# A change to a kernel

A Trainium2 kernel in raw Bass. Each change is traced through the code before it is run; then its result is given, and at the end why.

## The inputs

From the reference program:

~~~python
kernel_name = 'mk_xattn_ffn_d1_seqx_r8_2d0b1d'
~~~

The reference program's inputs, by name, type and shape:

~~~text
x: float32 [64, 64, 256]
ctx_2048: float32 [64, 64, 256]
_lenS2: int32 [64]
L0_xattn_w_q: float32 [256, 256]
L0_xattn_b_q: float32 [256]
L0_xattn_w_k: float32 [256, 256]
L0_xattn_b_k: float32 [256]
L0_xattn_w_v: float32 [256, 256]
L0_xattn_b_v: float32 [256]
L0_xattn_w_k_img: float32 [256, 256]
L0_xattn_b_k_img: float32 [256]
L0_xattn_w_v_img: float32 [256, 256]
L0_xattn_b_v_img: float32 [256]
L0_xattn_w_o: float32 [256, 256]
L0_xattn_b_o: float32 [256]
L0_xattn_g_q: float32 [256]
L0_xattn_g_k: float32 [256]
L0_xattn_g_k_img: float32 [256]
L0_ffn_gate_w: float32 [32, 256]
L0_ffn_Rg: float32 [128, 256]
L0_ffn_Ru: float32 [128, 256]
L0_ffn_Rd: float32 [128, 176]
L0_ffn_Ug: float32 [32, 128, 128]
L0_ffn_Cg: float32 [32, 176, 128]
L0_ffn_Uu: float32 [32, 128, 128]
L0_ffn_Cu: float32 [32, 176, 128]
L0_ffn_Ud: float32 [32, 128, 128]
L0_ffn_Cd: float32 [32, 256, 128]
L0_ffn_s_Rg: float32 [128, 256]
L0_ffn_s_Ug: float32 [128, 128]
L0_ffn_s_Cg: float32 [352, 128]
L0_ffn_s_Ru: float32 [128, 256]
L0_ffn_s_Uu: float32 [128, 128]
L0_ffn_s_Cu: float32 [352, 128]
L0_ffn_s_Rd: float32 [128, 352]
L0_ffn_s_Ud: float32 [128, 128]
L0_ffn_s_Cd: float32 [256, 128]
~~~

## The kernel

This version passes the check below. Parts that the changes do not touch are left out, as marked.

~~~python
from contextlib import ExitStack
import numpy as np
import concourse.bass as bass
from concourse import mybir
F32 = mybir.dt.float32
BF16 = mybir.dt.bfloat16
I32 = mybir.dt.int32
U32 = mybir.dt.uint32
ALU = mybir.AluOpType
ACT = mybir.ActivationFunctionType
AX = mybir.AxisListType
P = 128
BATCH, SEQ, DIM = 64, 64, 256
TOKENS = BATCH * SEQ
TILES = TOKENS // P
CH = DIM // P
HEADS, HD = 16, 16
PAIRS = HEADS // 2
GROUPS, GH = 2, 4
EXPERTS, TOPK = 32, 4
# ... lines 21 to 26 stand in the diff
SPAD = SCH * P
CAP = TOKENS + P
ETILES = (TOKENS * TOPK + EXPERTS * (P - 1)) // P + 1
DUMP = EXPERTS * CAP
FULL = TOKENS * TOPK // P
SPARE = ETILES - FULL
LN_EPS, RMS_EPS = 1e-5, 1e-6
ROW = DIM + 1
RAW = 2 * (RANK + INNER) + RANK + DIM
def live(i, n):
    return not isinstance(i, int) or 0 <= i < n
def past(i, k):
    return not isinstance(i, int) or i >= k
# ... lines 40 to 53 left out
def build(nc, a):
    ctx = ExitStack()
    with ctx:
        def sb(name, shape, dt=F32):
            return ctx.enter_context(nc.sbuf_tensor(name, shape, dt))
        def ps(name, shape):
            return ctx.enter_context(nc.psum_tensor(name, shape, F32))
# ... lines 61 to 68 left out
        ident = sb("ident", [P, P])
        tri = sb("tri", [P, P])
        ones = sb("ones", [P, P])
        tri_h = sb("tri_h", [P, P], BF16)
        ones_h = sb("ones_h", [P, P], BF16)
        headmask = sb("headmask", [P, GH])
        eiota = sb("eiota", [P, EXPERTS])
        ebase = sb("ebase", [P, EXPERTS])
        mhalf = sb("mhalf", [P, 2])
        wq = sb("wq", [P, CH, DIM])
        wkv = sb("wkv", [P, CH, 2 * DIM])
        wo = sb("wo", [P, CH, DIM])
        bq = sb("bq", [P, DIM])
        bk = sb("bk", [P, DIM])
        bo = sb("bo", [P, DIM])
        bv = sb("bv", [P, CH])
        gq = sb("gq", [P, CH])
# ... lines 86 to 92 stand in the diff
        down_w = sb("down_w", [P, EXPERTS, DIM])
        sup_w = sb("sup_w", [P, 2, SPAD])
        sdown_w = sb("sdown_w", [P, DIM])
# ... lines 96 to 108 stand in the diff
        def entries(engine, part, first, count, top, why):
            src = part[0:1, first:first + count] if isinstance(first, int) else part[0:1, bass.ds(first, count)]
            return nc.values_load_multi_w_load_instructions(
                src, engines=[engine], min_val=0, max_val=top, skip_runtime_bounds_check_because=why)[1]
        with ExitStack() as cx:
            def asb(name, shape, dt=F32):
                return cx.enter_context(nc.sbuf_tensor(name, shape, dt))
            def asem(name):
                return cx.enter_context(nc.semaphore(name))
            assert EXPERTS == TILES
            raw = asb("raw", [P, 2, RAW])
            o_ug, o_cg, o_uu, o_cu = 0, RANK, RANK + INNER, 2 * RANK + INNER
            o_ud, o_cd = 2 * (RANK + INNER), 2 * (RANK + INNER) + RANK
            sraw = asb("sraw", [P, 3 * RANK + 2 * SHARED + DIM])
            s_ug, s_cg, s_uu, s_cu = 0, RANK, RANK + SHARED, 2 * RANK + SHARED
            s_ud, s_cd = 2 * (RANK + SHARED), 2 * (RANK + SHARED) + RANK
# ... lines 125 to 167 left out
            free = asb("free", [P, EXPERTS])
# ... lines 169 to 172 left out
            s_ps = bank03[:, 0:GROUPS, :]
            kv_ps = bank03[:, 2, :]
            qkt_ps = bank03[:, 3, :].rearrange("p (c t) -> p c t", c=2 * CH)
            y_ps = bank4[:, DIM:2 * DIM]
            pt_ps = bank4[:, :].rearrange("p (c t) -> p c t", c=4)
            r_ps = bank5[:, 480:480 + EXPERTS]
            c_ps = bank5[:, 448:448 + EXPERTS]
            o_ps = bank5[:, 0:PAIRS * 2 * (HD + 1)].rearrange("p (g r d) -> p g r d", g=PAIRS, r=2)
            x2t_ps = bank6[:, 0:DIM]
            rgl_ps = bank6[:, 0:DIM + EXPERTS]
            xnt_ps = bank7[:, 0:DIM].rearrange("p (c t) -> p c t", c=CH)
            q_ps = bank7[:, 0:DIM]
            up_ps = bank7[:, 0:2 * INNER]
            down_ps = bank6[:, 0:DIM]
            ld_x, ld_ctx, ld_xres, v2_in, st_x1, st_x2t, sc_out = (
                [asem(f"{n}{k}") for k in range(2)]
                for n in ("ld_x", "ld_ctx", "ld_xres", "v2_in", "st_x1", "st_x2t", "sc_out"))
            ld_raw = [asem(f"ld_raw{k}") for k in range(2)]
            down_psum, down_kept, up_psum, up_kept = (asem(n) for n in ("down_psum", "down_kept", "up_psum", "up_kept"))
            st_fill = asem("st_fill")
            rows_done = asem("rows_done")
            ld_first, ld_next, ld_then, ld_shared = (
                asem(n) for n in ("ld_first", "ld_next", "ld_then", "ld_shared"))
# ... lines 196 to 201 stand in the diff
            xnt_psum, xnt_done, q_psum, kv_psum = (asem(n) for n in ("xnt_psum", "xnt_done", "q_psum", "kv_psum"))
            qb_done, kb_done, v_done, ssq_done, msq_done, rqk_done, kn_done = (
                asem(n) for n in ("qb_done", "kb_done", "v_done", "ssq_done", "msq_done", "rqk_done", "kn_done"))
            qkt_psum, ktm_done, s_psum, smax_done, ssub_done, prob_done = (
                asem(n) for n in ("qkt_psum", "ktm_done", "s_psum", "smax_done", "ssub_done", "prob_done"))
            pt_psum, pt0_done, pt1_done, o_psum, rsum_done, on_done, ot_psum, ot_done, y_psum, xrb_done, x1_done = (
                asem(n) for n in ("pt_psum", "pt0_done", "pt1_done", "o_psum", "rsum_done", "on_done", "ot_psum", "ot_done",
                                  "y_psum", "xrb_done", "x1_done"))
            ln2_st, ln2_mv, ln2_ve, ln2_rstd, xn2_done, x2t_psum, x2t_done = (
                asem(n) for n in ("ln2_st", "ln2_mv", "ln2_ve", "ln2_rstd", "xn2_done", "x2t_psum", "x2t_done"))
            rgu_psum, rgu_done, top_done, ntop_done, topi_done, topif_done, gexp_done, wden_done = (
                asem(n) for n in ("rgu_psum", "rgu_done", "top_done", "ntop_done", "topi_done",
                                  "topif_done", "gexp_done", "wden_done"))
            chosen_done, member_done, r_psum, rowof_done, picked_done, slotf_done, sloti_done, free_done = (
                asem(n) for n in ("chosen_done", "member_done", "r_psum", "rowof_done", "picked_done",
# ... lines 217 to 237 left out
            ld_no, found_done, found_psum = (asem(n) for n in ("ld_no", "found_done", "found_psum"))
            chain = asem("chain")
            def at_step(s, n):
                return isinstance(s, int) and s == n
            with nc.Block() as block:
                @block.sync
                def _(sp):
                    def constants(loads, done):
                        for tile, name in loads:
                            src = a[name].broadcast_to([P, DIM]) if name in ("bq", "bk", "bo") else a[name]
                            sp.dma_start(tile[:], src).then_inc(done, 16)
                    def body(s, ph):
                        i, b = s, ph % 2
                        if live(i, TILES):
                            if past(i, 2):
# ... lines 253 to 256 left out
                        if live(i, TILES):
                            if past(i, 2):
                                sp.wait_ge(kv_psum, i - 1)
                            src = ctx_t[i] if isinstance(i, int) else \
                                ctx_t[bass.ds(i, 1), :, :, :].rearrange("t p c k -> (t p) c k")
                            sp.dma_start(ctxt[:, b, :, :], src).then_inc(ld_ctx[b], 16)
# ... lines 263 to 265 left out
                        if live(i, TILES):
                            if past(i, 2):
# ... lines 268 to 274 left out
                        if live(i, TILES):
                            sp.wait_ge(v_done, i + 1)
                            if past(i, 2):
                                sp.wait_ge(o_psum, i - 1)
                            for n in range(2):
                                for r in range(2):
                                    sp.dma_start(v2[SEQ * r:SEQ * (r + 1), b, n, r, :, :],
                                                 v17[SEQ * n:SEQ * (n + 1), b, r, :, :]).then_inc(v2_in[b], 16)
                        i, b = s - 4, ph % 2
                        if live(i, TILES):
                            sp.wait_ge(x2t_done, i + 1)
                            sp.dma_start(at(xn2t_d, i), xn2t[:, b, :, :].rearrange("p c t -> p (c t)"))\
                                .then_inc(st_x2t[b], 16)
                        e, b = s, ph % 2
                        if live(e, EXPERTS):
                            if past(e, 2):
                                sp.wait_ge(up_psum, e - 1)
# ... lines 292 to 297 stand in the diff
                            sp.dma_start(srd_w[:, 0:2, :], a["srd"][0:2 * P].rearrange("(c p) r -> p c r", p=P))\
                                .then_inc(ld_shared, 16)
                            sp.dma_start(srd_w[0:SLAST, 2, :], a["srd"][2 * P:SHARED]).then_inc(ld_shared, 16)
                        if isinstance(s, int) and TILES <= s < TILES + 4:
                            n = SPARE * P // 4
                            k = s - TILES
                            sp.dma_start(xs_d[DUMP + k * n:DUMP + (k + 1) * n, :], a["spare"][k * n:(k + 1) * n])\
                                .then_inc(st_fill, 16)
# ... lines 306 to 311 stand in the diff
                        sp.wait_ge(st_x2t[k], 16 * TILES // 2)
                @block.tensor
                def _(pe):
                    def rank(s, ph):
                        i, b = s - 5, (ph - 5) % 2
                        if not live(i, TILES):
                            return
                        if live(s - 3, TILES):
                            pe.wait_ge(on_done, s - 2)
                        pe.wait_ge(member_done, i + 1)
                        nc.tensor.matmul(r_ps, tri_h[:, :], member[:, b, :], start=True, stop=True)
                        nc.tensor.matmul(c_ps, ones_h[:, :], member[:, b, :], start=True, stop=True).then_inc(r_psum, 1)
                    def p_turn(s, ph, r):
# ... lines 325 to 327 left out
                        if r == 0:
                            pe.wait_ge(prob_done, i + 1)
                            if past(i, 1):
# ... lines 331 to 333 left out
                        for k in range(4):
                            blk = 4 * r + k
                            m = nc.tensor.transpose(pt_ps[:, k, :], prob[:, b, blk, :], ident[:, :])
# ... lines 337 to 353 left out
                    def x_turn(s, ph):
# ... lines 355 to 360 left out
                        for c in range(CH):
                            m = nc.tensor.transpose(xnt_ps[:, c, :], xn1[:, b, c * P:(c + 1) * P], ident[:, :])
# ... lines 363 to 371 left out
                    def kv_in(s, ph):
# ... lines 373 to 377 left out
                        if past(i, 1):
# ... lines 379 to 384 left out
                    def qk_turn(s, ph):
# ... lines 386 to 390 left out
                        for c in range(CH):
                            nc.tensor.transpose(qkt_ps[:, c, :], qb[:, b, c * P:(c + 1) * P], ident[:, :])
                        for c in range(CH):
                            m = nc.tensor.transpose(qkt_ps[:, CH + c, :], kb[:, b, c * P:(c + 1) * P], ident[:, :])
                        m.then_inc(qkt_psum, 1)
                    def scores_ready(s, ph):
# ... lines 397 to 400 left out
                        if past(i, 1):
                            pe.wait_ge(ssub_done, i)
                    def scores(s, ph):
# ... lines 404 to 406 left out
                        for c in range(CH):
                            for n in range(2):
                                for g in range(GROUPS):
                                    feats = slice(64 * g, 64 * (g + 1))
# ... lines 411 to 414 left out
                    def x2_turn(s, ph):
# ... lines 416 to 419 left out
                        if past(i, 1):
# ... lines 421 to 423 left out
                        for c in range(CH):
                            m = nc.tensor.transpose(x2t_ps[:, c * P:(c + 1) * P], xn2[:, b, c * P:(c + 1) * P], ident[:, :])
# ... lines 426 to 434 left out
                    def o_turn(s, ph):
# ... lines 436 to 439 left out
                        for c in range(CH):
                            m = nc.tensor.transpose(pt_ps[:, c, :], on[:, b, c * P:(c + 1) * P], ident[:, :])
                        m.then_inc(ot_psum, 1)
                    def project(s, ph):
# ... lines 444 to 447 left out
                        for c in range(CH):
                            m = nc.tensor.matmul(y_ps, ot[:, b, c, :], wo[:, c, :], start=(c == 0), stop=(c == CH - 1))
                        m.then_inc(y_psum, 1)
                    def down_product(s, ph):
# ... lines 452 to 457 left out
                        nc.tensor.matmul(down_ps, raw[:, b, o_ud:o_ud + RANK], raw[:, b, o_cd:o_cd + DIM],
                                         start=True, stop=True).then_inc(down_psum, 1)
                    def up_products(s, ph):
# ... lines 461 to 465 left out
                        nc.tensor.matmul(up_ps[:, 0:INNER], raw[:, b, o_ug:o_ug + RANK],
                                         raw[:, b, o_cg:o_cg + INNER], start=True, stop=True)
                        nc.tensor.matmul(up_ps[:, INNER:2 * INNER], raw[:, b, o_uu:o_uu + RANK],
                                         raw[:, b, o_cu:o_cu + INNER], start=True, stop=True).then_inc(up_psum, 1)
                    def bias_product():
                        pe.wait_ge(set_up, 2 + CH)
                        pe.wait_ge(ld_then, 16 * len(loads_then))
                        for c in range(CH):
                            m = nc.tensor.matmul(bank4[:, 0:DIM], bv_cols[:, c, :], wo[:, c, :],
# ... lines 475 to 503 left out
                    for k in range(2):
                        m = nc.tensor.matmul(bank6[0:1, k * P:(k + 1) * P], found[:, k:k + 1],
                                             ident[:, :], start=True, stop=True)
                    m.then_inc(found_psum, 1)
                    pe.wait_ge(ld_shared, 4 * 16)
                    nc.tensor.matmul(bank03[:, 0, 0:SHARED], sraw[:, s_ug:s_ug + RANK], sraw[:, s_cg:s_cg + SHARED],
                                     start=True, stop=True)
                    nc.tensor.matmul(bank03[:, 1, 0:SHARED], sraw[:, s_uu:s_uu + RANK], sraw[:, s_cu:s_cu + SHARED],
                                     start=True, stop=True)
                    nc.tensor.matmul(bank03[:, 2, 0:DIM], sraw[:, s_ud:s_ud + RANK], sraw[:, s_cd:s_cd + DIM],
                                     start=True, stop=True).then_inc(sh_psum, 1)
                @block.scalar
                def _(act):
                    act.wait_ge(preset, 3)
                    def p_keep(s, ph, r, done):
# ... lines 519 to 522 left out
                        nc.scalar.activation(probt[:, b, 4 * r:4 * r + 4, :], pt_ps, ACT.Copy).then_inc(done, 1)
                    def body(s, ph):
# ... lines 525 to 527 left out
                        if live(i, TILES):
                            act.wait_ge(xnt_psum, i + 1)
                            nc.scalar.activation(xn1t[:, b, :, :], xnt_ps, ACT.Copy).then_inc(xnt_done, 1)
# ... lines 531 to 534 left out
                        if live(i, TILES):
                            act.wait_ge(qkt_psum, i + 1)
                            for c in range(CH):
                                nc.scalar.activation(qt[:, b, c, :], qkt_ps[:, c, :], ACT.Copy,
# ... lines 539 to 541 left out
                        if live(i, TILES):
                            kt = qkt_ps[:, CH:2 * CH, :].rearrange("p c (n k) -> p (c n) k", n=2)
                            for g in range(GH):
                                m = nc.scalar.activation(ktm[:, b, :, g, :], kt, ACT.Copy, scale=headmask[:, g:g + 1])
                            m.then_inc(ktm_done, 1)
                        p_keep(s, ph, 1, pt1_done)
                        if live(e, EXPERTS):
                            nc.scalar.activation(col(down_w, e), down_ps, ACT.Copy).then_inc(down_kept, 1)
                        i, b = s - 4, ph % 2
                        if live(i, TILES):
                            act.wait_ge(x2t_psum, i + 1)
                            if past(i, 2):
                                act.wait_ge(st_x2t[b], landed(i, 2, b) - 16)
                            nc.scalar.activation(xn2t[:, b, :, :].rearrange("p c t -> p (c t)"), x2t_ps,
                                                 ACT.Copy).then_inc(x2t_done, 1)
                        i, b = s - 1, (ph - 1) % 2
                        if live(i, TILES):
                            act.wait_ge(qb_done, i + 1)
                            if past(i, 1):
# ... lines 561 to 567 left out
                            if past(i, 2):
                                act.wait_ge(v2_in[b], landed(i, 2, b, 64) - 64)
                            nc.scalar.activation(
                                v17[:, b, :, :, 0:HD],
                                kv_ps[:, DIM:2 * DIM].rearrange("p (r g d) -> p r g d", r=2, g=PAIRS),
                                ACT.Copy).then_inc(v_done, 1)
                        i, b = s - 5, (ph - 5) % 2
                        if live(i, TILES):
# ... lines 576 to 581 left out
                            if past(i, 2):
                                act.wait_ge(sc_out[b], landed(i, 2, b, 64) - 64)
                            nc.scalar.activation(rgu[:, b, :, 0:DIM],
                                                 rgl[:, b, 0:DIM].unsqueeze(1).broadcast_to([P, TOPK, DIM]), ACT.Copy)
                            nc.scalar.activation(rgu[:, b, :, DIM:ROW].rearrange("p k o -> p (k o)"), col(names, i),
                                                 ACT.Copy).then_inc(rows_done, 1)
                        i, b = s - 3, (ph - 3) % 2
                        if live(i, TILES):
                            act.wait_ge(ot_psum, i + 1)
                            nc.scalar.activation(ot[:, b, :, :], pt_ps[:, 0:CH, :], ACT.Copy).then_inc(ot_done, 1)
# ... lines 592 to 595 left out
                        if live(i, TILES):
                            act.wait_ge(rgu_psum, i + 1)
                            if past(i, 2):
                                act.wait_ge(topi_done, i - 1)
                            nc.scalar.activation(rgl[:, b, :], rgl_ps, ACT.Copy).then_inc(rgu_done, 1)
                        if live(e, EXPERTS):
                            nc.scalar.activation(col(up_w, e), up_ps, ACT.Copy).then_inc(up_kept, 1)
# ... lines 603 to 609 left out
                def _(pool):
                    def scatter(s, ph, first, last):
# ... lines 612 to 614 left out
                        for k in range(first, last):
# ... lines 616 to 618 left out
                    def body(s, ph):
# ... lines 620 to 635 left out
                        if live(i, TILES):
                            if past(i, 2):
# ... lines 638 to 652 left out
                def _(dve):
# ... lines 654 to 664 left out
                    def slot_rows(s, ph):
# ... lines 666 to 669 left out
                        nc.vector.tensor_tensor(picked[:, b, :, :], chosen[:, b, :, :],
                                                rowof[:, b, :].unsqueeze(1).broadcast_to([P, TOPK, EXPERTS]),
                                                ALU.mult).then_inc(picked_done, 1)
# ... lines 673 to 675 left out
                        if past(i, 2):
# ... lines 677 to 695 left out
                    def norm1(s, ph):
                        i, b = s, ph % 2
                        if not live(i, TILES):
                            return
                        dve.wait_ge(ln1_rstd, i + 1)
                        nc.vector.tensor_scalar(xn1[:, b, :], xin[:, b, :], mean1[:, b, 0:1], rstd1[:, b, :],
                                                ALU.subtract, ALU.mult).then_inc(xn1_done, 1)
# ... lines 703 to 734 left out
                    def o_norm(s, ph):
# ... lines 736 to 742 left out
                        nc.vector.tensor_tensor(
                            ov, o_ps[:, :, :, 0:HD].rearrange("p g r d -> p (g r) d"),
                            rsum[:, b, :, :].rearrange("p g r -> p (g r)").unsqueeze(2).broadcast_to([P, HEADS, HD]),
                            ALU.mult).then_inc(on_done, 1)
                    def mean_square(s, ph):
# ... lines 748 to 751 left out
                        nc.vector.tensor_scalar(ssq[:, b, :], ssq[:, b, :], 1.0 / DIM, RMS_EPS, ALU.mult, ALU.add)\
                            .then_inc(msq_done, 1)
                    def k_norm(s, ph):
# ... lines 755 to 758 left out
                        nc.vector.tensor_scalar(kb[:, b, :], kb[:, b, :], rqk[:, b, 1:2], None, ALU.mult)\
                            .then_inc(kn_done, 1)
                    def gate_top(s, ph):
# ... lines 762 to 769 left out
                        nc.vector.tensor_scalar(ntop[:, b, :], top8[:, b, 0:1], -1.0, None, ALU.mult).then_inc(ntop_done, 1)
# ... lines 771 to 795 left out
                    def gate_weights(s, ph):
# ... lines 797 to 800 left out
                        nc.vector.scalar_tensor_tensor(out=wden[:, b, 0:1], in0=zsum[:, b, 0:1], scalar=1e-20,
                                                       in1=zsum[:, b, 1:2], op0=ALU.mult, op1=ALU.add)\
# ... lines 803 to 806 left out
                        nc.vector.tensor_scalar(col(weights, i), etop[:, b, :], wden[:, b, 1:2], None, ALU.mult)
                    def residual(s, ph):
# ... lines 809 to 813 left out
                        if past(i, 2):
                            dve.wait_ge(st_x1[b], landed(i, 2, b) - 16)
                        nc.vector.tensor_tensor(x1[:, b, :], y_ps, xrb[:, b, :], ALU.add).then_inc(x1_done, 1)
                        dve.wait_ge(x1_done, i + 1)
                        nc.vector.bn_stats(stats2[:, b, :], x1[:, b, :]).then_inc(ln2_st, 1)
                    def norm2(s, ph):
# ... lines 820 to 823 left out
                        nc.vector.tensor_scalar(xn2[:, b, :], x1[:, b, :], mean2[:, b, 0:1], rstd2[:, b, :],
                                                ALU.subtract, ALU.mult).then_inc(xn2_done, 1)
                    def set_up_biases():
                        dve.wait_ge(ld_next, 16 * len(loads_next))
                        nc.vector.tensor_tensor(gqk[:, :], gq[:, :], gk[:, :], ALU.mult).then_inc(set_up, 1)
                        dve.wait_ge(set_up, 1)
                        nc.vector.tensor_scalar(gqk[:, :], gqk[:, :], float(HD) ** -0.5, None, ALU.mult)\
                            .then_inc(set_up, 1)
                        for c in range(CH):
                            nc.vector.tensor_scalar(bv_cols[:, c, :], ones[:, :], bv[:, c:c + 1], None, ALU.mult)\
                                .then_inc(set_up, 1)
                    def body(s, ph):
                        if at_step(s, 1):
                            dve.wait_ge(ld_first, 16 * len(loads_first))
                        if at_step(s, 2):
                            set_up_biases()
                        if at_step(s, 3):
                            dve.wait_ge(ld_then, 16 * len(loads_then))
                            nc.vector.tensor_copy(tri_h[:, :], tri[:, :]).then_inc(halves_done, 1)
                            nc.vector.tensor_copy(ones_h[:, :], ones[:, :]).then_inc(halves_done, 1)
                            nc.vector.tensor_copy(free[:, :], ebase[:, :]).then_inc(free_done, 1)
                            dve.wait_ge(bias_psum, 1)
                            nc.vector.tensor_tensor(bo[:, :], bank4[:, 0:DIM], bo[:, :], ALU.add).then_inc(bo_done, 1)
# ... lines 847 to 857 stand in the diff
                            rank_keep(s, ph)
                        residual(s, ph)
                        choose(s, ph)
                        gate_weights(s, ph)
                        norm2(s, ph)
                        slot_rows(s, ph)
                    run(dve, body)
                    done = [0]
                    def step(ins):
                        ins.then_inc(chain, 1)
                        done[0] += 1
                        dve.wait_ge(chain, done[0])
# ... lines 870 to 872 left out
                    step(nc.vector.tensor_tensor(total_f[:, :], free[:, :], ebase[:, :], ALU.subtract))
# ... lines 874 to 876 left out
                    step(nc.vector.tensor_tensor_scan(ends[:, :], ones[:, 0:EXPERTS], tiles_f[:, :], 0.0,
                                                      ALU.mult, ALU.add))
                    step(nc.vector.tensor_tensor(over[:, :], ends[:, :], tile_no[:, 0:1].broadcast_to([P, EXPERTS]),
                                                 ALU.is_le))
                    step(nc.vector.tensor_tensor(skipped[:, :], over[:, :], tiles_f[:, :], ALU.mult))
# ... lines 882 to 884 left out
                    step(nc.vector.tensor_scalar(start[:, :], start[:, :], float(P), None, ALU.mult))
                    nc.vector.tensor_scalar(found[:, 0:1], owner[:, :], float(EXPERTS - 1), None, ALU.min)
                    step(nc.vector.scalar_tensor_tensor(out=row[:, :], in0=owner[:, :], scalar=float(CAP),
                                                        in1=start[:, :], op0=ALU.mult, op1=ALU.add))
# ... lines 889 to 891 left out
                    nc.vector.tensor_copy(table[:, 0, LOOK + FULL:LOOK + ETILES], eiota[0:1, :])
                    nc.vector.scalar_tensor_tensor(out=table[:, 1, LOOK + FULL:LOOK + ETILES], in0=tiles_f[0:1, :],
                                                   scalar=float(P), in1=ebase[0:1, :], op0=ALU.mult, op1=ALU.add)
                    dve.wait_ge(found_psum, 1)
                    step(nc.vector.tensor_copy(
                        table[:, :, LOOK:LOOK + FULL],
                        bank6[0:1, 0:2 * P].rearrange("p (c t) -> p c t", c=2)))
                    nc.vector.memset(sup_w[:, :, SHARED:SPAD], 0.0)
                    dve.wait_ge(sh_psum, 1)
                    nc.vector.tensor_copy(sup_w[:, 0, 0:SHARED], bank03[:, 0, 0:SHARED])
                    nc.vector.tensor_copy(sup_w[:, 1, 0:SHARED], bank03[:, 1, 0:SHARED])
                    step(nc.vector.tensor_copy(sdown_w[:, :], bank03[:, 2, 0:DIM]))
        with ExitStack() as cx:
            def esb(name, shape, dt=F32):
                return cx.enter_context(nc.sbuf_tensor(name, shape, dt))
            def esem(name):
                return cx.enter_context(nc.semaphore(name))
            RING, AHEAD = 4, 8
# ... lines 910 to 927 stand in the diff
             yo_done, name_done, fenced) = (esem(n) for n in (
# ... lines 929 to 935 stand in the diff
                if not isinstance(s, int) or s >= EXPERTS // 2:
                    return
                if s % GROUP == 0:
                    free_row[engine] = entries(engine, counts, first + s, GROUP, DUMP - P,
                                               "a region's base and at most TOKENS tokens")
                dst = xs_d[bass.ds(free_row[engine][s % GROUP], P), :].rearrange("(a b) d -> a (b d)", a=16)
                eng.dma_start(dst, a["tails"][first + s]).then_inc(tail_out[engine], 16)
            def run_experts(eng, body):
                pipeline(eng, 2 * AHEAD, N, N + LAG, AHEAD, body)
            DEPTH = 4
            x2t = esb("x2t", [P, DEPTH, CH, P])
            xr1 = esb("xr1", [P, DEPTH, DIM])
            rt = esb("rt", [P, 2, 2, P])
            sg = esb("sg", [P, 2, SCH, P])
            sh = esb("sh", [P, 2, SCH, P])
            srt = esb("srt", [P, 2, P])
            wts = esb("wts", [P, DEPTH, TOPK])
            got = esb("got", [P, DEPTH, TOPK, DIM])
            scaled = esb("scaled", [P, 2, 2, DIM])
            part = esb("part", [P, 2, 2, DIM])
            acc = esb("acc", [P, 2, 3, DIM])
            rt_ps = bank03[:, 0, 0:2 * P]
            g_ps = bank03[:, 1, 0:SPAD]
            u_ps = bank03[:, 2, 0:SPAD]
            srt_ps = bank03[:, 3, 0:P]
            sy_ps = [bank7[:, 0:DIM], bank6[:, 0:DIM]]
# ... lines 962 to 971 left out
            with nc.Block() as block:
                @block.sync
                def _(sp):
                    first = [None]
                    def expert(s, ph):
                        fill_tail(sp, mybir.EngineType.SP, s, 0)
                        i, b = s, ph % AHEAD
                        if live(i, N):
                            if b % RING == 0:
                                first[0] = entries(mybir.EngineType.SP, table[:, 1, :], i + LOOK, RING,
                                                   DUMP + (SPARE - 1) * P,
                                                   "clamped when the table was made")
                            if past(i, AHEAD):
                                sp.wait_ge(name_done, i - AHEAD + 1)
                            sp.dma_start(xg[:, b, :], xs_d[bass.ds(first[0][b % RING], P), :]).then_inc(ld_xg[b], 16)
# ... lines 987 to 989 left out
                    with sp.Fori(0, (N - FULL) // AHEAD) as g:
                        for u in range(AHEAD):
                            expert(g * AHEAD + (FULL + u), u)
                    def combine(s, ph):
                        i, b = s, ph % DEPTH
                        if live(i, TILES):
                            if past(i, DEPTH):
# ... lines 997 to 1000 left out
                        if live(i, TILES):
                            if past(i, DEPTH):
                                sp.wait_ge(sum_done, 3 * (i - DEPTH + 1))
                            sp.dma_start(xr1[:, b, :], at(x1_d, i)).then_inc(ld_x1[b], 16)
                            if isinstance(i, int) and i == 0:
                                for k in range(RING):
                                    sp.wait_ge(st_y[k], 16 * N // RING)
# ... lines 1008 to 1016 left out
                @block.tensor
                def _(pe):
                    owners = [None]
                    def expert(s, ph):
                        if ph % AHEAD == 0:
                            owners[0] = entries(mybir.EngineType.PE, table[:, 0, :], s - DOWN + LOOK,
                                                DOWN - UP + AHEAD, EXPERTS - 1,
                                                "clamped to the last expert when the table was made")
                        def weight(w, lag):
                            e = owners[0][DOWN - lag + ph % AHEAD]
                            return w[:, bass.ds(e, 1), :].rearrange("p e n -> p (e n)")
                        i, b = s - DOWN, (ph - DOWN) % 2
                        if live(i, N):
# ... lines 1030 to 1053 stand in the diff
                            pe.wait_ge(xgt_done, i + 1)
                            nc.tensor.matmul(gu_ps[b][:, 0:INNER], xgt[:, b, 0, :], w[:, 0:INNER],
                                             start=True, stop=True)
                            nc.tensor.matmul(gu_ps[b][:, INNER:2 * INNER], xgt[:, b, 1, :], w[:, INNER:2 * INNER],
                                             start=True, stop=True).then_inc(gu_psum, 1)
                        i = s - TURN
                        if live(i, N):
                            b = (ph - TURN) % AHEAD
                            pe.wait_ge(ld_xg[b], landed(i, AHEAD, b))
                            if past(i, 1):
                                pe.wait_ge(xgt_done, i)
                            for c in range(2):
                                m = nc.tensor.transpose(xgt_ps[:, c * P:(c + 1) * P],
                                                        xg[:, b, c * P:(c + 1) * P], ident[:, :])
                            m.then_inc(xgt_psum, 1)
                    run_experts(pe, expert)
                    def combine(s, ph):
                        i, b = s - 4, ph % 2
                        if live(i, TILES):
                            if past(i, 2):
# ... lines 1074 to 1093 left out
                                m = nc.tensor.matmul(u_ps[:, c * P:(c + 1) * P], sup_w[:, 1, c * P:(c + 1) * P],
                                                     rt[:, b, 1, :], start=True, stop=True)
                            m.then_inc(u_psum, 1)
                        i, b = s - 1, (ph - 1) % 2
                        if live(i, TILES):
                            d = (ph - 1) % DEPTH
                            pe.wait_ge(ld_x2t[d], landed(i, DEPTH, d))
                            for r in range(2):
                                for c in range(CH):
                                    m = nc.tensor.matmul(rt_ps[:, r * P:(r + 1) * P], srgu_w[:, c, r, :],
                                                         x2t[:, d, c, :], start=(c == 0), stop=(c == CH - 1))
                            m.then_inc(rt_psum, 1)
                    run_combine(pe, combine)
# ... lines 1107 to 1116 stand in the diff
                            nc.scalar.activation(gated[:, b, :], gu_ps[b][:, 0:INNER], ACT.Silu).then_inc(gated_done, 1)
                        i, b = s - TURN, (ph - TURN) % 2
                        if live(i, N):
                            act.wait_ge(xgt_psum, i + 1)
                            nc.scalar.activation(xgt[:, b, :, :].rearrange("p c t -> p (c t)"), xgt_ps, ACT.Copy)\
                                .then_inc(xgt_done, 1)
                    run_experts(act, expert)
                    def combine(s, ph):
                        i, b = s - 3, (ph - 3) % 2
                        if live(i, TILES):
                            act.wait_ge(srt_psum, i + 1)
                            nc.scalar.activation(srt[:, b, :], srt_ps, ACT.Copy).then_inc(srt_done, 1)
# ... lines 1129 to 1134 left out
                        if live(i, TILES):
                            act.wait_ge(rt_psum, i + 1)
                            nc.scalar.activation(rt[:, b, :, :].rearrange("p c t -> p (c t)"), rt_ps, ACT.Copy)\
# ... lines 1138 to 1140 left out
                def _(pool):
                    def expert(s, ph):
                        fill_tail(pool, mybir.EngineType.Pool, s, EXPERTS // 2)
                        i, b = s - LAG, (ph - LAG) % RING
                        if live(i, N):
                            if past(i, RING):
                                pool.wait_ge(fenced, i - RING + 1)
                            pool.wait_ge(yo_done, 2 * i + 2)
                            nc.gpsimd.tensor_tensor(fence[:, b:b + 1], ones[:, 0:1], ones[:, 0:1], ALU.mult)\
# ... lines 1150 to 1154 left out
                    def combine(s, ph):
                        i, b, d = s - 4, ph % 2, ph % DEPTH
                        if live(i, TILES):
                            pool.wait_ge(wts_done, i + 1)
                            pool.wait_ge(ld_got[d], landed(i, DEPTH, d))
                            nc.gpsimd.tensor_tensor(scaled[:, b, :, :], got[:, d, 0:2, :],
                                                    wts[:, d, 0:2].unsqueeze(2).broadcast_to([P, 2, DIM]), ALU.mult)\
                                .then_inc(scaled_done, 1)
                            if past(i, 2):
# ... lines 1164 to 1169 left out
                            nc.gpsimd.tensor_tensor(part[:, b, 1, :], part[:, b, 0, :], xr1[:, d, :], ALU.add)\
                                .then_inc(part_done, 1)
                    run_combine(pool, combine)
                @block.vector
                def _(dve):
                    def expert(s, ph):
                        i, b = s - DOWN, (ph - DOWN) % 2
                        if live(i, N):
                            o = (ph - DOWN) % RING
                            dve.wait_ge(ye_psum, i + 1)
                            if past(i, RING):
                                dve.wait_ge(st_y[o], landed(i, RING, o) - 16)
# ... lines 1182 to 1196 stand in the diff
                            dve.wait_ge(xgt_psum, i + 1)
                            if past(i, AHEAD):
                                dve.wait_ge(yo_done, 2 * (i - AHEAD + 1))
                            nc.vector.tensor_copy(name_f[:, b, :], xg[:, b, DIM:ROW]).then_inc(name_done, 1)
                    run_experts(dve, expert)
                    def combine(s, ph):
                        i, b = s - 2, ph % 2
                        if live(i, TILES):
                            dve.wait_ge(sg_done, i + 1)
                            dve.wait_ge(u_psum, i + 1)
                            nc.vector.tensor_tensor(sh[:, b, :, :].rearrange("p c t -> p (c t)"), u_ps,
                                                    sg[:, b, :, :].rearrange("p c t -> p (c t)"), ALU.mult)\
                                .then_inc(sh_done2, 1)
                        i, b, d = s - 4, ph % 2, ph % DEPTH
                        if live(i, TILES):
                            if past(i, 2):
# ... lines 1213 to 1218 left out
                            for k in range(2):
                                dve.wait_ge(sum_done, 3 * i + k + 1)
                                nc.vector.scalar_tensor_tensor(
                                    out=acc[:, b, k + 1, :], in0=got[:, d, 2 + k, :], scalar=wts[:, d, 2 + k:3 + k],
                                    in1=acc[:, b, k, :], op0=ALU.mult, op1=ALU.add).then_inc(sum_done, 1)
                        i, b = s - 1, (ph - 1) % DEPTH
                        if live(i, TILES):
                            nc.vector.tensor_scalar(wts[:, b, :], col(weights, i), 1.0, None, ALU.mult)\
                                .then_inc(wts_done, 1)
                    run_combine(dve, combine)
def kernel(**inputs):
# ... lines 1230 to 1232 left out
    def rows(w):
# ... lines 1234 to 1236 left out
    def filler(first, tiles):
        f = np.zeros((tiles, P, ROW), np.float32)
        f[:, :, DIM] = TOKENS * TOPK + first * P + np.arange(tiles * P).reshape(tiles, P)
# ... lines 1240 to 1245 left out
    arrays = {
        "x": x,
        "ctxt": ctx.T.reshape(CH, P, TOKENS).transpose(1, 0, 2),
        "ident": np.eye(P, dtype=np.float32),
# ... lines 1250 to 1253 left out
        "ebase": np.tile(np.arange(EXPERTS, dtype=np.float32) * CAP, (P, 1)),
# ... lines 1255 to 1258 left out
        "wq": rows(get["xattn_w_q"]),
        "wkv": np.concatenate([rows(get["xattn_w_k_img"]), rows(wv)], axis=2),
        "wo": rows(get["xattn_w_o"]),
# ... lines 1262 to 1264 left out
        "rgu": np.concatenate([rows(get["ffn_Rg"]), rows(get["ffn_Ru"]), rows(get["ffn_gate_w"])], axis=2),
        "rd": get["ffn_Rd"].T.reshape(2, HALF, RANK).transpose(1, 0, 2),
        "srgu": np.stack([rows(get["ffn_s_Rg"]), rows(get["ffn_s_Ru"])], axis=2),
# ... lines 1268 to 1281 left out
~~~

## The check

Each version is built for the chip and then run in the instruction-level simulator with its race detector on. The run must end, and the outputs must be finite and agree with the reference within bounds. A version can fail by a data race, a semaphore race, a deadlock, NaN or inf, wrong values, a read of memory that it has not written, or a refusal by the build. The simulator fills memory that was never written with NaN and refuses most reads of bytes that still belong to an earlier tile.

## Change 1, to the kernel above

~~~diff
--- before.py
+++ after.py
@@ -21,6 +21,8 @@
 RANK = 128
 INNER = 176
 HALF = INNER // 2
+REST = 64
+MOST = INNER - REST
 SHARED = 2 * INNER
 SCH = 3
 SLAST = SHARED - 2 * P
@@ -86,7 +88,8 @@
         gk = sb("gk", [P, CH])
         gqk = sb("gqk", [P, CH])
         rgu_w = sb("rgu_w", [P, CH, DIM + EXPERTS])
-        rd_w = sb("rd_w", [HALF, 2, RANK])
+        rd_a = sb("rd_a", [MOST, RANK])
+        rd_b = sb("rd_b", [P, RANK])
         srgu_w = sb("srgu_w", [P, CH, 2, RANK])
         srd_w = sb("srd_w", [P, SCH, RANK])
         up_w = sb("up_w", [P, EXPERTS, 2 * INNER])
@@ -96,13 +99,15 @@
         names = sb("names", [P, TILES, TOPK])
         weights = sb("weights", [P, TILES, TOPK])
         bank03 = ps("bank03", [P, 4, 512])
-        bank4, bank5, bank6, bank7 = (ps(f"bank{k}", [P, 512]) for k in range(4, 8))
+        bank4, bank5 = (ps(f"bank{k}", [P, 512]) for k in range(4, 6))
+        bank67 = ps("bank67", [P, 2, 512])
+        bank6, bank7 = bank67[:, 0, :], bank67[:, 1, :]
         loads_first = [(ident, "ident"), (wq, "wq"), (bq, "bq")]
         loads_next = [(wkv, "wkv"), (bk, "bk"), (gq, "gq"), (gk, "gk"), (headmask, "headmask"), (ones, "ones"),
                       (bv, "bv")]
         loads_then = [(wo, "wo"), (bo, "bo"), (rgu_w, "rgu"), (eiota, "eiota"), (tri, "tri"),
-                      (ebase, "ebase"), (names, "names"), (rd_w, "rd")]
-        LOOK = 11
+                      (ebase, "ebase"), (names, "names")]
+        LOOK = 12
         GROUP = 4
         table = sb("table", [1, 2, ETILES + 2 * LOOK + 2], I32)
         counts = sb("counts", [1, EXPERTS], I32)
@@ -196,6 +201,7 @@
             set_up = asem("set_up")
             bias_psum, bo_done = asem("bias_psum"), asem("bo_done")
             halves_done = asem("halves_done")
+            ld_rd = asem("ld_rd")
             sh_psum = asem("sh_psum")
             preset = asem("preset")
             ln1_st, ln1_mv, ln1_ve, ln1_rstd, xn1_done = (asem(n) for n in ("ln1_st", "ln1_mv", "ln1_ve", "ln1_rstd", "xn1_done"))
@@ -292,6 +298,11 @@
                             sp.dma_start(raw[:, b, :], at(a["raw"], e)).then_inc(ld_raw[b], 16)
                         if at_step(s, 0):
                             constants(loads_then, ld_then)
+                            sp.dma_start(rd_a[0:HALF, :], a["rd"][:, 0, :]).then_inc(ld_rd, 16)
+                            sp.dma_start(rd_a[HALF:MOST, :], a["rd"][0:MOST - HALF, 1, :]).then_inc(ld_rd, 16)
+                            for r in range(2):
+                                sp.dma_start(rd_b[REST * r:REST * (r + 1), :], a["rd"][MOST - HALF:HALF, 1, :])\
+                                    .then_inc(ld_rd, 16)
                         if at_step(s, TILES):
                             sp.dma_start(sraw[:, :], a["sraw"]).then_inc(ld_shared, 16)
                             sp.dma_start(srgu_w[:], a["srgu"]).then_inc(ld_shared, 16)
@@ -306,6 +317,7 @@
                     sp.dma_start(tile_no[:, :], a["tileno"]).then_inc(ld_no, 16)
                     run(sp, body)
                     sp.wait_ge(st_fill, 16 * 4)
+                    sp.wait_ge(ld_rd, 16 * 4)
                     sp.wait_ge(ld_shared, 4 * 16)
                     for k in range(2):
                         sp.wait_ge(st_x1[k], 16 * TILES // 2)
@@ -847,11 +859,11 @@
                         norm1_stats(s, ph)
                         norm1_mean(s, ph)
                         k_bias(s, ph)
+                        norm1(s, ph)
                         soft_max(s, ph)
                         mean_square(s, ph)
                         o_norm(s, ph)
                         soft(s, ph)
-                        norm1(s, ph)
                         k_norm(s, ph)
                         gate_top(s, ph)
                         if not live(s - 4, TILES):
@@ -910,18 +922,18 @@
             xg = esb("xg", [P, AHEAD, ROW])
             xgt = esb("xgt", [P, 2, 2, P])
             gated = esb("gated", [P, 2, INNER])
-            h = esb("h", [P, 2, INNER])
-            ht = esb("ht", [HALF, 2, 2, P])
-            rdt = esb("rdt", [P, 2, P])
+            h = esb("h", [P, RING, INNER])
+            ht = esb("ht", [P, 2, 3, P])
+            rdt = esb("rdt", [P, 2, 2, P])
             yo = esb("yo", [P, RING, DIM])
             name_f = esb("name_f", [P, AHEAD, 1])
             name_i = esb("name_i", [P, RING, 1], I32)
             fence = esb("fence", [P, RING])
             xgt_ps = bank03[:, 0, 0:2 * P]
-            ht_ps = [bank03[0:HALF, 1, 0:2 * P], bank7[0:HALF, 0:2 * P]]
+            ht_ps = bank03[:, 1, 0:3 * P].rearrange("p (c m) -> p c m", c=3)
             gu_ps = [bank03[:, 2 + k, 0:2 * INNER] for k in range(2)]
             y_ps = [bank4[:, 0:DIM], bank5[:, 0:DIM]]
-            rd_ps = bank6[:, 0:P]
+            rd_ps = bank67[:, :, 0:P]
             ld_xg = [esem(f"ld_xg{k}") for k in range(AHEAD)]
             st_y = [esem(f"st_y{k}") for k in range(RING)]
             (xgt_psum, xgt_done, gu_psum, gated_done, h_done, ht_psum, ht_done, rd_psum, rdt_done, ye_psum,
@@ -929,7 +941,7 @@
                  "xgt_psum", "xgt_done", "gu_psum", "gated_done", "h_done", "ht_psum", "ht_done", "rd_psum",
                  "rdt_done", "ye_psum", "yo_done", "name_done", "fenced"))
             N = ETILES
-            TURN, UP, HTURN, RDOWN, DOWN, LAG = 3, 5, 7, 9, 11, 12
+            TURN, UP, HTURN, RDOWN, DOWN, LAG = 3, 5, 8, 10, 12, 13
             tail_out = {mybir.EngineType.SP: esem("tail_out0"), mybir.EngineType.Pool: esem("tail_out1")}
             free_row = {}
             def fill_tail(eng, engine, s, first):
@@ -1030,24 +1042,28 @@
                             pe.wait_ge(rdt_done, i + 1)
                             if past(i, 2):
                                 pe.wait_ge(yo_done, 2 * (i - 1))
-                            nc.tensor.matmul(y_ps[b], rdt[:, b, :], weight(down_w, DOWN), start=True, stop=True)\
+                            nc.tensor.matmul(y_ps[b], rdt[:, (ph - DOWN) // 2 % 2, b, :], weight(down_w, DOWN), start=True, stop=True)\
                                 .then_inc(ye_psum, 1)
-                        i, b = s - RDOWN, (ph - RDOWN) % 2
-                        if live(i, N):
-                            pe.wait_ge(ht_done, i + 1)
-                            if past(i, 1):
+                        i, b = s - RDOWN, (ph - RDOWN) // 2 % 2
+                        if (ph - RDOWN) % 2 == 0 and live(i, N):
+                            pe.wait_ge(ht_done, i + 2)
+                            if past(i, 2):
                                 pe.wait_ge(rdt_done, i)
-                            for c in range(2):
-                                m = nc.tensor.matmul(rd_ps, rd_w[:, c, :], ht[:, b, c, :],
-                                                     start=(c == 0), stop=(c == 1))
-                            m.then_inc(rd_psum, 1)
-                        i, b = s - HTURN, (ph - HTURN) % 2
-                        if live(i, N):
-                            pe.wait_ge(h_done, i + 1)
-                            for c in range(2):
-                                m = nc.tensor.transpose(ht_ps[b][:, c * P:(c + 1) * P],
-                                                        h[:, b, c * HALF:(c + 1) * HALF], ident[:, :])
-                            m.then_inc(ht_psum, 1)
+                            for t in range(2):
+                                nc.tensor.matmul(rd_ps[:, t, :], rd_a[:, :], ht[0:MOST, b, t, :], start=True, stop=False)
+                            for t in range(2):
+                                rows = slice(REST * t, REST * (t + 1))
+                                m = nc.tensor.matmul(rd_ps[:, t, :], rd_b[rows, :], ht[rows, b, 2, :],
+                                                     start=False, stop=True)
+                            m.then_inc(rd_psum, 2)
+                        i, k = s - HTURN, (ph - HTURN) % RING
+                        if (ph - HTURN) % 2 == 0 and live(i, N):
+                            pe.wait_ge(h_done, i + 2)
+                            if past(i, 2):
+                                pe.wait_ge(ht_done, i)
+                            for t in range(2):
+                                nc.tensor.transpose(ht_ps[0:MOST, t, :], h[:, k + t, 0:MOST], ident[:, :])
+                            nc.tensor.transpose(ht_ps[:, 2, :], h[:, k:k + 2, MOST:INNER], ident[:, :])                                .then_inc(ht_psum, 2)
                         i, b = s - UP, (ph - UP) % 2
                         if live(i, N):
                             w = weight(up_w, UP)
@@ -1107,10 +1123,10 @@
                 @block.scalar
                 def _(act):
                     def expert(s, ph):
-                        i, b = s - RDOWN, (ph - RDOWN) % 2
-                        if live(i, N):
-                            act.wait_ge(rd_psum, i + 1)
-                            nc.scalar.activation(rdt[:, b, :], rd_ps, ACT.Copy).then_inc(rdt_done, 1)
+                        i, b = s - RDOWN, (ph - RDOWN) // 2 % 2
+                        if (ph - RDOWN) % 2 == 0 and live(i, N):
+                            act.wait_ge(rd_psum, i + 2)
+                            nc.scalar.activation(rdt[:, b, :, :], rd_ps, ACT.Copy).then_inc(rdt_done, 2)
                         i, b = s - UP, (ph - UP) % 2
                         if live(i, N):
                             act.wait_ge(gu_psum, i + 1)
@@ -1182,15 +1198,14 @@
                             nc.vector.tensor_copy(yo[:, o, :], y_ps[b]).then_inc(yo_done, 1)
                             nc.vector.tensor_copy(name_i[:, o, :], name_f[:, (ph - DOWN) % AHEAD, :])\
                                 .then_inc(yo_done, 1)
-                        i, b = s - HTURN, (ph - HTURN) % 2
-                        if live(i, N):
-                            dve.wait_ge(ht_psum, i + 1)
-                            nc.vector.tensor_copy(ht[:, b, :, :].rearrange("p c t -> p (c t)"), ht_ps[b])\
-                                .then_inc(ht_done, 1)
+                        i, b = s - HTURN, (ph - HTURN) // 2 % 2
+                        if (ph - HTURN) % 2 == 0 and live(i, N):
+                            dve.wait_ge(ht_psum, i + 2)
+                            nc.vector.tensor_copy(ht[:, b, :, :], ht_ps).then_inc(ht_done, 2)
                         i, b = s - UP, (ph - UP) % 2
                         if live(i, N):
                             dve.wait_ge(gated_done, i + 1)
-                            nc.vector.tensor_tensor(h[:, b, :], gu_ps[b][:, INNER:2 * INNER], gated[:, b, :], ALU.mult)\
+                            nc.vector.tensor_tensor(h[:, (ph - UP) % RING, :], gu_ps[b][:, INNER:2 * INNER], gated[:, b, :], ALU.mult)\
                                 .then_inc(h_done, 1)
                         i, b = s - 4, (ph - 4) % AHEAD
                         if live(i, N):
~~~

### Trace

1. Hunks in diff order.
 - Constants: `REST = 64`, `MOST = 112`.
 - SBUF: `rd_w` becomes `rd_a` [112, 128] and `rd_b` [128, 128].
 - PSUM and table: banks 6 and 7 come from one tensor `bank67`; `rd` leaves `loads_then`; `LOOK` goes 11 to 12.
 - New semaphore `ld_rd`.
 - Four loads on the sync queue fill `rd_a` and `rd_b`.
 - The sync engine waits `ld_rd` for 64 at the end of the first block.
 - `norm1` moves ahead of `soft_max` in the vector body.
 - `h` gets 4 slots, `ht` becomes [P, 2, 3, P], `rdt` becomes [P, 2, 2, P], `ht_ps` is one buffer in bank 1, `rd_ps` spans banks 6 and 7.
 - Lags: HTURN 7 to 8, RDOWN 9 to 10, DOWN 11 to 12, LAG 12 to 13.
 - PE, scalar and vector: HTURN and RDOWN run once per pair of tiles, on even phases, and increment by 2.

2. Weights. `a["rd"]` is [88, 2, 128], feature `c*88+p`. `rd_a[0:88]` holds features 0..87, and `rd_a[88:112]` takes rows 0..23 of half 1, features 88..111. `rd_b` gets rows 24..87 of half 1 twice, features 112..175, 64 rows each. Four loads give 64, and `sp.wait_ge(ld_rd, 16 * 4)` holds before the block ends. The first readers are in the next block. This closes.

3. Table. N is (16384+4064)//128+1 = 160 and FULL is 128. The PE reads from `s - 12 + 12 = s`, with count 12-5+8 = 15. Stages end at s = 172, so the last group starts at 168 and ends at 183. The table has 160+24+2 = 186 entries. The largest UP index is 7+7 = 14, below 15. The line that fills the padding is left out. Bounds close.

4. Pair indices. HTURN is 8, so even `ph` gives even i, and k = i%4 is 0 or 2, so `k:k+2` stays inside four slots. In the loop, (ph-10)//2%2 has period 4 in phases, which divides 8. DOWN reads `rdt[:, i//2%2, i%2, :]`, matching the scalar write. The last pair is 158 and 159. This closes.

5. Are the operands legal? `ht_ps[0:112, t, :]` receives a [128, 112] transpose. `ht_ps[:, 2, :]` takes `h[:, k:k+2, 112:176]`, 2*64 = 128 columns, so rows 0..63 are tile i and 64..127 are tile i+1. The partitions come from dim 0 alone. Three blocks of 128 fp32 make 1536 bytes, inside a bank. Whether the builder accepts a 3-D input to a transpose or an increment of 2 on a compute instruction cannot be settled here; a little risk stays open.

6. Does the wide copy `nc.vector.tensor_copy(ht[:, b, :, :], ht_ps)` read unwritten PSUM at partitions 112..127, blocks 0 and 1? The earlier block ends with a product into `bank03[:, 1, 0:SHARED]`, 128 partitions by 352 columns, in the same tensor. Columns 0..255 therefore hold finite data, and the RDOWN product reads only `ht[0:MOST, b, t, :]`. This closes.

7. Accumulation. t=0 is in bank 6 and t=1 in bank 7, so the second `start=True` clears no bits of the first group. The trailing K=64 products sit on rows 0..63 and 64..127 and write different banks, so the warning in the Trainium skill's PSUM page on different row tiles in one bank is respected between them. The sums cover features 0..111 and 112..175. This closes.

8. Reuse of the new buffers.
 - `ht_ps`: pair i waits `ht_done >= i`, which pair i-2 brings.
 - `rd_ps`: pair i waits `rdt_done >= i`.
 - `rdt`: pair i overwrites pair i-4, read by DOWN at steps i+8 and i+9; the scalar engine waits for `rd_psum` of step i+10.
 - `ht`: pair i-4 is read at step i+6; the vector engine waits for `ht_psum` of step i+8.
 - `h`: slot i%4 is rewritten at step i+9, after the vector engine waited for `ht_psum` of the transposes at step i+8.
 The TensorE page says that matmuls complete in program order, so a later PE increment covers earlier reads. All close.

9. Which waits went with the old HTURN block? It ran each step with `pe.wait_ge(h_done, i + 1)`. The UP block writes `gu_ps[b]` with b = i%2, and its only wait is `pe.wait_ge(xgt_done, i + 1)`. So gu(i) overwrites gu(i-2), read by the Silu and by `nc.vector.tensor_tensor(h[...], gu_ps[b][:, INNER:2 * INNER], gated[:, b, :], ...)`. What protects these reads?
 Before the change, PE step s = i+5 first ran HTURN for tile s-7 = i-2 and waited `h_done >= i-1`, so h(i-2) was complete. The guard was that wait.

10. After the change, i odd, for example i = 3, s = 8: HTURN handles pair 0 and waits `h_done >= 2`, so h(1) is complete before gu(3) writes bank 3. Closed for odd tiles.
 For i = 2, s = 7: (7-8)%2 is 1, so HTURN does not run. At step 6 its i was -2, not live. DOWN and RDOWN are not live either. PE then waits `xgt_done >= 3` and writes `gu_ps[0]`, bank 2, columns 0..351. h(0) reads columns 176..351 of that bank.

11. Does `xgt_done >= 3` order h(0) indirectly? On the scalar engine, xgt(2) is at step 5, after Silu(0) at step 5 in its FIFO. That covers the Silu read. The scalar engine's waits there are `gu_psum` and `xgt_psum`, both from PE, and RDOWN is not live; none comes from the vector engine. h(0) only waits `gated_done >= 1` and can be late.
 The load path is `ld_xg` for tile 2 or 3, and the sync wait on `name_done` starts only at tile 8. No edge leads from h(0) to gu(2).

12. A middle even tile, i = 40, s = 45. HTURN last ran at step 44 for pair 36, waiting `h_done >= 38`, which proves h(37), while h(38) is needed. DOWN at step 45 is tile 33 and waits `yo_done >= 64`, which the vector engine reaches in its step 43 DOWN part, ahead of h(38) in the same step. RDOWN at step 44 is pair 34 and waits `ht_done >= 36`, vector step 42. xgt(40) again brings only Silu(38). The hole is there at every even tile from 2 on, up to i = 158.

13. The same hole reaches `gated`: Silu(2) writes `gated[:, 0, :]` after `gu_psum >= 3`, and that no longer implies that h(0) has read the slot. The PE, scalar and vector hunks print every line around these accesses, so no unseen wait can stand between.

14. Does the pairing hang? The PE stages wait for work of other engines from earlier steps (such as `h_done`, `ht_done`, `rdt_done`, `yo_done`), and the scalar and vector stages wait for work of the same step or an earlier one. No cycle appears.
 The moved `norm1` now waits `ln1_rstd` before `soft_max`; the lines that produce it, and the PE read of `xn1`, are left out, so its order cannot be closed either way.

15. Weighing. The unordered pair in steps 10 to 12 does not depend on unseen lines: PE writes bank 2 for tile 2 with nothing ordering it after the vector read for tile 0, and the two may also meet as a PSUM bank conflict. A race detector should see it whatever the timing. Below it rank the builder's possible refusal (step 5) and the hidden neighbours of `norm1` (step 14). Wrong values would only follow from the same race. The forecast is a data race on `gu_ps`, with `gated` next.

Verdict before the run: it fails with a data race (chance of passing: 6 in 100).

### Result

The version was refused by the build.

~~~text
AssertionError: matmul: the stationary operand (lhsT) lowers to [[704, 128], [176, 2], [1, 64]], which must be a [K, M] pattern with exactly one free dimension (got 3 dims including the partition dim); slice or rearrange lhsT so its free dims merge (the compiler back end: "RHS AP can only have one free dimension")
  line 1085, in _: run_experts(pe, expert)
  line 956, in run_experts: pipeline(eng, 2 * AHEAD, N, N + LAG, AHEAD, body)
  line 46, in pipeline: body(s, s)
  line 1066, in expert: nc.tensor.transpose(ht_ps[:, 2, :], h[:, k:k + 2, MOST:INNER], ident[:, :])                                .then_inc(ht_psum, 2)
~~~

## Trying a fix

The builder refuses the stationary operand of the third HTURN transpose, `h[:, k:k + 2, MOST:INNER]`. A row of `h` holds RING * INNER = 704 elements; two slots lie 176 apart and each gives 64 columns, so [176, 2] and [1, 64] cannot merge. The new shared transpose of two tails set this off. The repair must lay the tails side by side: a tensor of RING slots of REST columns makes the pair one run of 128 and keeps three transposes per pair. The product that fills `h` becomes two writes, with `h_done` on the second. No other printed transpose or product has this slip. Trace steps 10 to 13 also hold: UP needs its own `h_done` wait before reusing `gu_ps[b]` and thereby `gated`.

~~~diff
--- before.py
+++ after.py
@@ -923,5 +923,6 @@
             xgt = esb("xgt", [P, 2, 2, P])
             gated = esb("gated", [P, 2, INNER])
-            h = esb("h", [P, RING, INNER])
+            h = esb("h", [P, RING, MOST])
+            h_rest = esb("h_rest", [P, RING, REST])
             ht = esb("ht", [P, 2, 3, P])
             rdt = esb("rdt", [P, 2, 2, P])
@@ -1063,10 +1064,13 @@
                                 pe.wait_ge(ht_done, i)
                             for t in range(2):
-                                nc.tensor.transpose(ht_ps[0:MOST, t, :], h[:, k + t, 0:MOST], ident[:, :])
-                            nc.tensor.transpose(ht_ps[:, 2, :], h[:, k:k + 2, MOST:INNER], ident[:, :])                                .then_inc(ht_psum, 2)
+                                nc.tensor.transpose(ht_ps[0:MOST, t, :], h[:, k + t, :], ident[:, :])
+                            nc.tensor.transpose(ht_ps[:, 2, :], h_rest[:, k:k + 2, :].rearrange("p t c -> p (t c)"),
+                                                ident[:, :]).then_inc(ht_psum, 2)
                         i, b = s - UP, (ph - UP) % 2
                         if live(i, N):
                             w = weight(up_w, UP)
                             pe.wait_ge(xgt_done, i + 1)
+                            if past(i, 2):
+                                pe.wait_ge(h_done, i - 1)
                             nc.tensor.matmul(gu_ps[b][:, 0:INNER], xgt[:, b, 0, :], w[:, 0:INNER],
                                              start=True, stop=True)
@@ -1206,6 +1210,9 @@
                         if live(i, N):
                             dve.wait_ge(gated_done, i + 1)
-                            nc.vector.tensor_tensor(h[:, (ph - UP) % RING, :], gu_ps[b][:, INNER:2 * INNER], gated[:, b, :], ALU.mult)\
-                                .then_inc(h_done, 1)
+                            o = (ph - UP) % RING
+                            nc.vector.tensor_tensor(h[:, o, :], gu_ps[b][:, INNER:INNER + MOST],
+                                                    gated[:, b, 0:MOST], ALU.mult)
+                            nc.vector.tensor_tensor(h_rest[:, o, :], gu_ps[b][:, INNER + MOST:2 * INNER],
+                                                    gated[:, b, MOST:INNER], ALU.mult).then_inc(h_done, 1)
                         i, b = s - 4, (ph - 4) % AHEAD
                         if live(i, N):
~~~

The tails of slots k and k+1 now form one run of 128 columns, and 112 + 64 columns per slot keep the space total of `h`. The new UP wait asks for tile i-2, which the vector engine makes two steps earlier, so no cycle forms; it orders both the PSUM and the `gated` reuse. Risks left are the increments of 2, the row-tiled accumulation into banks 6 and 7, and the moved `norm1` beside left-out lines. A pass is likelier than not. Chance of passing: 76 in 100.

The patched version passed the check.

The pass confirms that the merged tails build, and that the increments of 2 and the moved `norm1` pass the check; it was not run on a chip. The patch cures the fault, at the price of a second vector product per tile. The `h_done` wait repeats HTURN's for odd tiles. No run tested it alone, so the race is argued, not shown. The try says that the repair must lay the tails side by side; that is too strong. Splitting the third transpose into two, one per tile, each with a single run of 64 columns, was another place to mend, though no run tried it.

## Why change 1 failed

The deciding rule is in the builder's message: a stationary operand must lower to a pattern with exactly one free dimension. The Trainium skill's TensorE page gives a transpose as `out = in.T @ identity`, which makes the data that operand. Before the change each HTURN transpose read `h[:, b, c * HALF:(c + 1) * HALF]`, one run inside one tile.

The second fault has its own rule: values in PSUM may be overwritten only after their last read. The old per-step wait of HTURN on `h_done` supplied that for every tile.

On a chip. The build refuses this version, so no program exists and nothing reaches a chip.

The trace in hindsight. Step 5 went wrong. It counted 2*64 = 128 columns and noted that the partitions come from dim 0, but never wrote out the steps of the free dims. It named the 3-D transpose input as a doubt, left it as "a little risk", and step 15 ranked it below the race. A build refusal comes before any detector runs.

Its other doubt, an increment of 2, is answered: the patched version keeps `.then_inc(ht_psum, 2)` and builds. Step 14 left the place of `norm1` open, and the patched version passes with it unchanged. Step 14 was wrong to call the PE read of `xn1` left out: `x_turn` prints the transpose of `xn1[:, b, c * P:(c + 1) * P]`, and only lines around it are left out.

The failing version was never simulated, so the race of steps 9 to 13 was not shown by a run. The argument of steps 10 to 13 holds on the printed lines, as long as the helper `pipeline`, most of which is left out, adds no wait of its own between stages.

To carry over. When a change batches two tiles into one transpose or matmul, write the stationary operand as [step, count] pairs and check that its free dims merge into one. A column total of 128 does not show this, and the check belongs ahead of any race analysis.
